# First full kernel: gated FFN with per-batch LoRA, followed by an int4-dequantized projection with bias and residual, in raw Bass with hand-placed SBUF and split float32r matmuls

A Trainium2 kernel in raw Bass, reviewed for correctness before it was run.

## The reference

~~~python
import numpy as np
import jax
import jax.numpy as jnp
def _softmax(x, axis=-1):
    return jax.nn.softmax(x, axis=axis)
def _gelu(x):
    return jax.nn.gelu(x, approximate=True)
def _silu(x):
    return jax.nn.silu(x)
def _sigmoid(x):
    return jax.nn.sigmoid(x)
def _layernorm(x, axis=-1, eps=1e-05):
    m = jnp.mean(x, axis=axis, keepdims=True)
    v = jnp.var(x, axis=axis, keepdims=True)
    return (x - m) / jnp.sqrt(v + eps)
def _scatter_add(tgt, idx, src, axis=0):
    return tgt.at[idx].add(src)
def _segment_sum(src, seg, n):
    return jax.ops.segment_sum(src, seg, n)
kernel_name = 'mk_adaln_ffn_d1_seqx_r8_f11693'
def setup_inputs(seed: int=0):
    np.random.seed(seed)
    _w = jnp.asarray
    def _rec_inputs():
        import jax
        import jax.numpy as jnp
        _rk = jax.random.key(seed)
        x = 7.22e-05 + 1 * jax.random.normal(jax.random.fold_in(_rk, 1), (8, 128, 512), jnp.float32)
        _lenS = 128 - jax.random.randint(jax.random.fold_in(_rk, 7), (8,), 0, max(1, 128 // 4) + 1, jnp.int32)
        _lenS2 = 128 - jax.random.randint(jax.random.fold_in(_rk, 8), (8,), 0, max(1, 128 // 4) + 1, jnp.int32)
        itok_B_2_6 = jax.random.randint(jax.random.fold_in(_rk, 11), (8,), 2, 7, jnp.int32)
        return (x, itok_B_2_6)
    x, itok_B_2_6 = _rec_inputs()
    def _L0_cond_setup():
        import jax, jax.numpy as jnp
        import numpy as np
        B, N, H, F = (4, 64, 512, 1376)
        L, R, RANK = (1, 16, 16)
        SCALE = 0.5
        key = jax.random.key(seed)
        ks = jax.random.split(key, 12)
        nrm = lambda k, shape, fan: jax.random.normal(k, shape, jnp.float32) * fan ** (-0.5)
        inp = {'x': jax.random.normal(ks[0], (B, N, H), jnp.float32), 'W_gate': nrm(ks[1], (F, H), H), 'W_up': nrm(ks[2], (F, H), H), 'W_down': nrm(ks[3], (H, F), F), 'A_gate': nrm(ks[4], (L, R, RANK, H), H), 'B_gate': nrm(ks[5], (L, R, F, RANK), RANK), 'A_up': nrm(ks[6], (L, R, RANK, H), H), 'B_up': nrm(ks[7], (L, R, F, RANK), RANK), 'A_down': nrm(ks[8], (L, R, RANK, F), F), 'B_down': nrm(ks[9], (L, R, H, RANK), RANK), 'lora_indices': jax.random.randint(ks[10], (B,), 0, R), 'layer_idx': 0}
        return inp
    _L0_cond_all = _L0_cond_setup()
    _L0_cond_in = {k: v for k, v in _L0_cond_all.items() if k in ('W_gate', 'W_up', 'W_down', 'A_gate', 'B_gate', 'A_up', 'B_up', 'A_down', 'B_down')}
    del _L0_cond_all
    def _L0_ffn_setup():
        import jax, jax.numpy as jnp
        import numpy as np
        GROUP_SIZE = 128
        def dequantize_int4(weight_q, scale, zero_point, group_size):
            out_f, in_f = weight_q.shape
            n_groups = in_f // group_size
            w = weight_q.astype(jnp.float32).reshape(out_f, n_groups, group_size)
            w = (w - zero_point[:, :, None]) * scale[:, :, None]
            return w.reshape(out_f, in_f)
        key = jax.random.key(seed)
        k1, k2, k3, k4, k5 = jax.random.split(key, 5)
        B, S, D_IN, D_OUT = (2, 256, 512, 512)
        n_groups = D_IN // GROUP_SIZE
        x = jax.random.normal(k1, (B, S, D_IN), dtype=jnp.float32)
        weight_q = jax.random.randint(k2, (D_OUT, D_IN), 0, 16, dtype=jnp.int32)
        scale = jax.random.uniform(k3, (D_OUT, n_groups), dtype=jnp.float32, minval=0.001, maxval=0.02)
        zero_point = jax.random.uniform(k4, (D_OUT, n_groups), dtype=jnp.float32, minval=0.0, maxval=15.0)
        bias = jax.random.normal(k5, (D_OUT,), dtype=jnp.float32)
        return {'x': x, 'weight_q': weight_q, 'scale': scale, 'zero_point': zero_point, 'bias': bias}
    _L0_ffn_all = _L0_ffn_setup()
    _L0_ffn_in = {k: v for k, v in _L0_ffn_all.items() if k in ('weight_q', 'scale', 'zero_point', 'bias')}
    del _L0_ffn_all
    return {'x': x, 'itok_B_2_6': itok_B_2_6, 'L0_cond_W_gate': _L0_cond_in['W_gate'], 'L0_cond_W_up': _L0_cond_in['W_up'], 'L0_cond_W_down': _L0_cond_in['W_down'], 'L0_cond_A_gate': _L0_cond_in['A_gate'], 'L0_cond_B_gate': _L0_cond_in['B_gate'], 'L0_cond_A_up': _L0_cond_in['A_up'], 'L0_cond_B_up': _L0_cond_in['B_up'], 'L0_cond_A_down': _L0_cond_in['A_down'], 'L0_cond_B_down': _L0_cond_in['B_down'], 'L0_ffn_weight_q': _L0_ffn_in['weight_q'], 'L0_ffn_scale': _L0_ffn_in['scale'], 'L0_ffn_zero_point': _L0_ffn_in['zero_point'], 'L0_ffn_bias': _L0_ffn_in['bias']}
def reference(x, itok_B_2_6, L0_cond_W_gate, L0_cond_W_up, L0_cond_W_down, L0_cond_A_gate, L0_cond_B_gate, L0_cond_A_up, L0_cond_B_up, L0_cond_A_down, L0_cond_B_down, L0_ffn_weight_q, L0_ffn_scale, L0_ffn_zero_point, L0_ffn_bias):
    import jax
    import jax.numpy as jnp
    def _L0_cond_ref(x, W_gate, W_up, W_down, A_gate, B_gate, A_up, B_up, A_down, B_down, lora_indices, layer_idx):
        import jax, jax.numpy as jnp
        import numpy as np
        B, N, H, F = (4, 64, 512, 1376)
        L, R, RANK = (1, 16, 16)
        SCALE = 0.5
        def lora_add(base, inp, A, B):
            Ab = A[layer_idx][lora_indices]
            Bb = B[layer_idx][lora_indices]
            t = jnp.einsum('bri,bni->bnr', Ab, inp)
            return base + jnp.einsum('bor,bnr->bno', Bb, t) * SCALE
        gate = lora_add(jnp.einsum('bnh,fh->bnf', x, W_gate), x, A_gate, B_gate)
        up = lora_add(jnp.einsum('bnh,fh->bnf', x, W_up), x, A_up, B_up)
        act = jax.nn.silu(gate) * up
        down = lora_add(jnp.einsum('bnf,hf->bnh', act, W_down), act, A_down, B_down)
        return down
    def _L0_ffn_ref(x, weight_q, scale, zero_point, bias):
        import jax, jax.numpy as jnp
        import numpy as np
        GROUP_SIZE = 128
        def dequantize_int4(weight_q, scale, zero_point, group_size):
            out_f, in_f = weight_q.shape
            n_groups = in_f // group_size
            w = weight_q.astype(jnp.float32).reshape(out_f, n_groups, group_size)
            w = (w - zero_point[:, :, None]) * scale[:, :, None]
            return w.reshape(out_f, in_f)
        w = dequantize_int4(weight_q, scale, zero_point, GROUP_SIZE).astype(x.dtype)
        return jnp.einsum('bsi,oi->bso', x, w) + bias
    x = x + _L0_ffn_ref(_L0_cond_ref(x, L0_cond_W_gate, L0_cond_W_up, L0_cond_W_down, L0_cond_A_gate, L0_cond_B_gate, L0_cond_A_up, L0_cond_B_up, L0_cond_A_down, L0_cond_B_down, itok_B_2_6, 0), L0_ffn_weight_q, L0_ffn_scale, L0_ffn_zero_point, L0_ffn_bias)
    return x
_drawn_inputs = setup_inputs
def setup_inputs(seed=0):
    import zlib
    import numpy as np
    out = dict(_drawn_inputs(seed))
    spreads = {}
    factors = {}
    for name, (base, spread) in spreads.items():
        noise = np.random.default_rng([zlib.crc32(name.encode()), seed]).standard_normal(out[name].shape)
        drawn = base * np.exp(spread * noise) if base else spread * noise
        out[name] = jnp.asarray(drawn.astype(out[name].dtype))
    for name, factor in factors.items():
        out[name] = (out[name] * factor).astype(out[name].dtype)
    return out
~~~

## The kernel

A first version; none has passed the check yet.

The kernel computes x + dequant_linear(LoRA-FFN(x)) for 8 batches of 128 tokens in one launch. It keeps near-fp32 accuracy by splitting every matmul operand into a float32r high part and a float32r remainder, and it stacks the LoRA terms onto the main accumulations. The feature axis F is cut into eleven tiles by a strided mapping, so that 32x32 DVE transposes give the layout the matmuls need. One arena is overlaid by phase, and semaphores order SP, ACT, DVE, PE and Pool through a two-slot pipeline.

~~~python
from contextlib import ExitStack
import concourse.bass as bass
from concourse import mybir
F32 = mybir.dt.float32
F32R = mybir.dt.float32r
I32 = mybir.dt.int32
ALU = mybir.AluOpType
ACT = mybir.ActivationFunctionType
P = 128
Q = 32
NB, T, H, F, R = 8, 128, 512, 1376, 16
NT = NB * T
HALF = NT // 2
KT = H // P
FB = F // Q
FT = -(-FB // 4)
FQ = FT * Q
F3 = 3 * FQ
LAST = F - F3
NL = LAST // Q
KL = 3 * Q
PAIRS = NB // 2
PT = 2 * T
LORA_SCALE = 0.5
PROLOGUE_TILES = 2
def adaln_ffn(nc, x, idx, w_gate, w_up, w_down, a_gate, b_gate, a_up, b_up, a_down, b_down,
              wq, scale, zero_point, bias, out):
    gu_w = (w_gate, w_up)
    gu_a = (a_gate, a_up)
    gu_b = (b_gate, b_up)
    x_flat = x.rearrange("b t h -> (b t) h")
    out_flat = out.rearrange("b t h -> (b t) h")
    idx_row = idx.rearrange("(a b) -> a b", a=1)
    with ExitStack() as ctx:
        size = 212736
        arena = ctx.enter_context(nc.sbuf_tensor("arena", [P, size // 4], F32))
        base = nc.sbuf_base - size
        base = (base + 31) // 32 * 32
        places = {}
        top = [0]
        def room(name, nbytes):
            places[name] = base + top[0]
            top[0] += nbytes
            assert top[0] <= size, (name, top[0])
        def at(name, place, shape, dt=F32, plus=0):
            return nc.alloc_sbuf_tensor_at(name, shape, dt, offset=places[place] + plus)
        room("tokens", 2 * KT * NT * 4)
        room("act", 2 * FT * NT * 4)
        room("wring", 2 * 2 * 2 * KT * P * 4)
        room("wx", 2 * 2 * KT * P * 4)
        room("wy", 2 * KT * P * 4)
        room("temps", 4 * HALF * 4)
        room("by", 2 * FQ * 4 * 4)
        room("bhl", 2 * 2 * P * 4)
        room("sring", 2 * PAIRS * 2 * P * 4)
        room("ady", PAIRS * FQ * 4)
        room("adring", 2 * 2 * P * 4)
        room("tstack", 2 * NT * 4)
        room("wd0", 2 * (FT - 1) * P * 4 + PAIRS * 2 * P * 4)
        room("mask", PT * 4)
        room("sz", 2 * 4 * KT * 4)
        xt_hi = at("xt_hi", "tokens", [P, KT, NT], F32R)
        xt_lo = at("xt_lo", "tokens", [P, KT, NT], F32R, KT * NT * 4)
        dt_hi = at("dt_hi", "tokens", [P, KT, NT], F32R)
        dt_lo = at("dt_lo", "tokens", [P, KT, NT], F32R, KT * NT * 4)
        act_hi = at("act_hi", "act", [P, FT, NT], F32R)
        act_lo = at("act_lo", "act", [P, FT, NT], F32R, FT * NT * 4)
        early = 2 * NT * 4
        x_in = at("x_in", "act", [P, NT // Q, P], F32, early)
        x_tr = at("x_tr", "act", [P, KT, NT], F32, early + 16384)
        a_in = at("a_in", "act", [P, 2, H], F32, early + 32768)
        low = FT * NT * 4 + early
        b_in = at("b_in", "act", [P, 2, 2, FB * R], F32, low)
        a_hi = at("a_hi", "act", [P, KT, PAIRS, 2, Q], F32R, low + 11264)
        a_lo = at("a_lo", "act", [P, KT, PAIRS, 2, Q], F32R, low + 11264 + 4096)
        ad_in = at("ad_in", "act", [P, PAIRS, FQ], F32, low + 11264 + 8192)
        ident = at("ident", "act", [P, P], F32, low + 11264 + 8192 + 5632)
        a_perm = at("a_perm", "act", [P, 2, KT, P], F32, low + 11264 + 8192 + 5632 + 512)
        w_in = at("w_in", "wx", [P, 2, 2, 4, P])
        w_tr = at("w_tr", "wy", [P, 2, KT, P])
        w_hi = at("w_hi", "wring", [P, 2, 2, KT, P], F32R)
        w_lo = at("w_lo", "wring", [P, 2, 2, KT, P], F32R, 2 * 2 * KT * P * 4)
        silu = at("silu", "temps", [P, 2, HALF])
        actf = at("actf", "temps", [P, 2, HALF], F32, 2 * HALF * 4)
        b_tr = at("b_tr", "by", [P, 2, 4 * FQ])
        b_hi = at("b_hi", "bhl", [P, 2, P], F32R)
        b_lo = at("b_lo", "bhl", [P, 2, P], F32R, 2 * P * 4)
        b_stack = at("b_stack", "sring", [P, 2, PAIRS, 2, P], F32R)
        ad_tr = at("ad_tr", "ady", [P, PAIRS, FT, Q])
        ad_parts = at("ad_parts", "adring", [P, 2, 2, 2, 2, Q], F32R)
        t_stack = at("t_stack", "tstack", [P, 2, NT], F32R)
        bd_tr = at("bd_tr", "tstack", [P, PAIRS, KT, P])
        bd_in = at("bd_in", "wd0", [P, PAIRS, 2, 4, KT * R])
        t_val = at("t_val", "wd0", [P, 2, PT], F32, 8192)
        t_hi = at("t_hi", "wd0", [P, 2, PT], F32R, 8192 + 2048)
        t_lo = at("t_lo", "wd0", [P, 2, PT], F32R, 8192 + 4096)
        mask = at("mask_t", "mask", [P, PT])
        wd_in = at("wd_in", "by", [P, 4, FQ])
        wd_tr = at("wd_tr", "by", [P, FT, P], F32, 4 * FQ * 4)
        part = (FT - 1) * P * 4
        wd_hi = [at(f"wd_hi{s}", p, [P, FT - 1, P], F32R) for s, p in enumerate(("wd0", "wring"))]
        wd_lo = [at(f"wd_lo{s}", p, [P, FT - 1, P], F32R, part) for s, p in enumerate(("wd0", "wring"))]
        wl_hi = [at(f"wl_hi{s}", p, [P, PAIRS, P], F32R, 2 * part) for s, p in enumerate(("wd0", "wring"))]
        wl_lo = [at(f"wl_lo{s}", p, [P, PAIRS, P], F32R, 2 * part + PAIRS * P * 4)
                 for s, p in enumerate(("wd0", "wring"))]
        td_a = at("td_a", "wy", [P, HALF])
        td_b = at("td_b", "wy", [P, HALF], F32, HALF * 4)
        wq_int = at("wq_int", "temps", [P, 16, P], I32)
        wq_val = at("wq_val", "temps", [P, 16, P], F32)
        wq_tr = at("wq_tr", "wy", [P, 2, H])
        wq_hi = at("wq_hi", "tstack", [P, KT, H], F32R)
        wq_lo = at("wq_lo", "sring", [P, KT, H], F32R)
        scale_t = at("scale_t", "sz", [P, 16])
        zero_t = at("zero_t", "sz", [P, 16], F32, 64)
        bias_t = at("bias_t", "bhl", [P, H])
        res = at("res", "wx", [P, 4, H])
        def bank(name):
            return ctx.enter_context(nc.psum_tensor(name, [P, HALF], F32))
        gate_ps = [bank(f"gate_ps{h}") for h in range(2)]
        up_ps = [bank(f"up_ps{h}") for h in range(2)]
        td_ps = [bank(f"td_ps{h}") for h in range(2)]
        down_ps = [bank(f"down_ps{h}") for h in range(2)]
        a_ps = td_ps
        t_ps = down_ps
        y_ps = gate_ps + up_ps
        def sem(name):
            return ctx.enter_context(nc.semaphore(name))
        x_landed = [sem(f"x_landed{c}") for c in range(4)]
        w_landed = [sem(f"w_landed{s}") for s in range(2)]
        a_landed, b_landed, ad_landed, bd_landed = (sem(n + "_landed") for n in ("a", "b", "ad", "bd"))
        stack_landed = [sem(f"stack_landed{s}") for s in range(2)]
        t_landed = [sem(f"t_landed{h}") for h in range(2)]
        wd_landed, wq_landed, sz_landed, bias_landed = (sem(n) for n in ("wd_l", "wq_l", "sz_l", "bias_l"))
        res_landed = [sem(f"res_landed{s}") for s in range(4)]
        out_stored = [sem(f"out_stored{s}") for s in range(4)]
        consts = sem("consts")
        mask_made = sem("mask_made")
        x_tred, x_hied, x_loed = sem("x_tred"), sem("x_hied"), sem("x_loed")
        a_permuted = sem("a_permuted")
        a_tred, a_hied, a_loed = sem("a_tred"), sem("a_hied"), sem("a_loed")
        w_tred, w_hied, w_loed = sem("w_tred"), sem("w_hied"), sem("w_loed")
        b_tred, b_hied, b_loed = sem("b_tred"), sem("b_hied"), sem("b_loed")
        ad_tred, ad_hied, ad_loed = sem("ad_tred"), sem("ad_hied"), sem("ad_loed")
        bd_tred = sem("bd_tred")
        t_done, t_hied, t_loed = sem("t_done"), sem("t_hied"), sem("t_loed")
        bank_read = sem("bank_read")
        unit_done = sem("unit_done")
        silu_done, act_done, act_hied, act_loed = (sem(n) for n in ("silu_done", "act_done", "act_hied", "act_loed"))
        td_used = sem("td_used")
        td_done, td_copied, td_summed, td_masked, td_hied, td_loed = (
            sem(n) for n in ("td_done", "td_copied", "td_summed", "td_masked", "td_hied", "td_loed"))
        wd_tred, wd_hied, wd_loed = sem("wd_tred"), sem("wd_hied"), sem("wd_loed")
        down_done, down_hied = sem("down_done"), sem("down_hied")
        wq_zeroed, wq_scaled = sem("wq_zeroed"), sem("wq_scaled")
        wq_tred, wq_hied, wq_loed = sem("wq_tred"), sem("wq_hied"), sem("wq_loed")
        biased = sem("biased")
        y_done, y_added = sem("y_done"), sem("y_added")
        block = ctx.enter_context(nc.Block())
        W_DMAS = 2 * 4 * 2
        W_LAST_DMAS = 2 * 4
        STACK_DMAS = PAIRS * 3
        T_DMAS = 2 * 2 * 3
        def peeled(j):
            return j, j // 2 + 1, j % 2
        def in_loop(i, step):
            return i * 2 + PROLOGUE_TILES + step, i + 2 + step // 2, step % 2
        ROUNDS = (FT - 1 - PROLOGUE_TILES) // 2
        @block.sync
        def _(sp):
            def load_x(c):
                rows = x_flat[c * PT:(c + 1) * PT, :].rearrange("(b r) (q c) -> q r b c", r=Q, q=4)
                for q in range(4):
                    sp.dma_start(x_in[q * Q:(q + 1) * Q, c * 8:(c + 1) * 8, :], rows[q]).then_inc(x_landed[c], 16)
            def load_w(j, slot, last=False):
                for g in range(2):
                    three = gu_w[g][0:F3, :].rearrange("(a r j) (q c) -> q r a j c", a=3, r=Q, q=4)
                    four = gu_w[g][F3:F, :].rearrange("(r j) (q c) -> q r j c", r=Q, q=4)
                    for q in range(4):
                        rows = slice(q * Q, (q + 1) * Q)
                        sp.dma_start(w_in[rows, slot, g, 0:3, :], three[q, :, :, j, :]).then_inc(w_landed[slot], 16)
                        if not last:
                            sp.dma_start(w_in[rows, slot, g, 3, :], four[q, :, j, :]).then_inc(w_landed[slot], 16)
            def move_stack(tile):
                j, use, slot = tile
                sp.wait_ge(b_loed, j + 1)
                for p in range(PAIRS):
                    for s, src in enumerate((b_hi, b_hi, b_lo)):
                        sp.dma_start(b_stack[s * Q:(s + 1) * Q, slot, p, :, :].bitcast(F32),
                                     src[p * Q:(p + 1) * Q, :, :].bitcast(F32)).then_inc(stack_landed[slot], 16)
            def move_t(h):
                sp.wait_ge(t_loed, h + 1)
                for p in range(2):
                    for g in range(2):
                        for s, src in enumerate((t_hi, t_lo, t_hi)):
                            rows = slice((2 * p + g) * Q, (2 * p + g + 1) * Q)
                            cols = slice(h * HALF + p * PT, h * HALF + (p + 1) * PT)
                            sp.dma_start(t_stack[s * Q:(s + 1) * Q, g, cols].bitcast(F32),
                                         src[rows, h, :].bitcast(F32)).then_inc(t_landed[h], 16)
            load_x(0)
            load_w(0, 0)
            load_x(1)
            load_x(2)
            load_x(3)
            load_w(1, 1)
            ids = [sp.value_load(idx_row[0:1, b:b + 1], min_val=0, max_val=R - 1) for b in range(NB)]
            for b in range(NB):
                rows = slice(b % 2 * R, b % 2 * R + R)
                for q in range(4):
                    n = FQ if q < 3 else LAST
                    sp.dma_start(ad_in[q * Q + b % 2 * R:q * Q + b % 2 * R + R, b // 2, 0:n],
                                 a_down[0, ids[b], :, q * FQ:q * FQ + n]).then_inc(ad_landed, 16)
            move_t(0)
            move_stack(peeled(0))
            move_t(1)
            for b in range(NB):
                sp.dma_start(bd_in[3 * Q:P, b // 2, b % 2, :, :],
                             b_down[0, ids[b]].rearrange("(q r t) c -> r q (t c)", q=4, r=Q)).then_inc(bd_landed, 16)
            for q in range(4):
                for src, dst in ((scale, scale_t), (zero_point, zero_t)):
                    sp.dma_start(dst[q * Q:(q + 1) * Q, :], src.rearrange("(b r) g -> g r b", r=Q)[q],
                                 allow_slow_non_contiguous=True).then_inc(sz_landed, 16)
            def period(tile, after):
                j, use, slot = tile
                sp.wait_ge(w_tred, j * 2 + 2)
                load_w(j + 2, slot)
                move_stack(after)
            for j in range(PROLOGUE_TILES):
                period(peeled(j), peeled(j + 1))
            with sp.Fori(0, ROUNDS - 1) as i:
                for step in range(2):
                    period(in_loop(i, step), in_loop(i, step + 1))
            period_j = FT - 3
            sp.wait_ge(w_tred, 2 * period_j + 2)
            load_w(FT - 1, period_j % 2, last=True)
            move_stack(peeled(FT - 2))
            move_stack(peeled(FT - 1))
            def load_wd(t):
                wd_rows = w_down.rearrange("(q r t) f -> t r q f", q=4, r=Q)[t]
                if t:
                    sp.wait_ge(wd_tred, t)
                for q in range(4):
                    n = FQ if q < 3 else LAST
                    sp.dma_start(wd_in[q * Q:(q + 1) * Q, :, 0:n],
                                 wd_rows[:, :, q * FQ:q * FQ + n]).then_inc(wd_landed, 16)
            load_wd(0)
            load_wd(1)
            sp.wait_ge(act_loed, 2 * FT)
            for q in range(4):
                sp.dma_start(wq_int[q * Q:(q + 1) * Q, :, :],
                             wq.rearrange("(b r) (q c) -> q r b c", r=Q, q=4)[q]).then_inc(wq_landed, 16)
            sp.dma_start(bias_t[:, :], bias.rearrange("(a n) -> a n", a=1).broadcast_to([P, H])).then_inc(bias_landed, 16)
            def load_res(n):
                if n >= 4:
                    sp.wait_ge(out_stored[n % 4], 16 * (n // 4))
                sp.dma_start(res[:, n % 4, :], x_flat[n * P:(n + 1) * P, :]).then_inc(res_landed[n % 4], 16)
            for n in range(4):
                load_res(n)
            load_wd(2)
            load_wd(3)
            for n in range(NB):
                sp.wait_ge(y_added, n + 1)
                sp.dma_start(out_flat[n * P:(n + 1) * P, :], res[:, n % 4, :]).then_inc(out_stored[n % 4], 16)
                if n + 4 < NB:
                    load_res(n + 4)
            for s in range(4):
                sp.wait_ge(out_stored[s], 16 * (NB // 4))
        @block.gpsimd
        def _(pool):
            nc.gpsimd.memset(ident[:, :], 0.0).then_inc(consts, 1)
            nc.gpsimd.memset(mask[0:Q, :], LORA_SCALE).then_inc(consts, 1)
            pool.wait_ge(consts, 2)
            nc.gpsimd.affine_select(out=ident[:, :], in_=ident[:, :], compare_op=ALU.not_equal, fill=1.0, base=0,
                                    pattern=[[-1, P]], channel_multiplier=1).then_inc(consts, 1)
            nc.gpsimd.affine_select(out=mask[0:Q, 0:T], in_=mask[0:Q, 0:T], compare_op=ALU.is_ge, fill=0.0,
                                    base=R - 1, pattern=[[0, T]], channel_multiplier=-1).then_inc(consts, 1)
            nc.gpsimd.affine_select(out=mask[0:Q, T:PT], in_=mask[0:Q, T:PT], compare_op=ALU.is_ge, fill=0.0,
                                    base=-R, pattern=[[0, T]], channel_multiplier=1).then_inc(consts, 1)
            pool.wait_ge(bias_landed, 16)
            for n in range(NB):
                pool.wait_ge(res_landed[n % 4], 16 * (n // 4 + 1))
                nc.gpsimd.tensor_tensor(res[:, n % 4, :], res[:, n % 4, :], bias_t[:, :], ALU.add).then_inc(biased, 1)
        @block.scalar
        def _(act):
            ids = [act.value_load(idx_row[0:1, b:b + 1], min_val=0, max_val=R - 1) for b in range(NB)]
            for g in range(2):
                for b in range(NB):
                    act.dma_start(a_in[b * R:(b + 1) * R, g, :], gu_a[g][0, ids[b]]).then_inc(a_landed, 16)
            for b in range(NB):
                rows = slice(b // 2 * Q, (b // 2 + 1) * Q)
                for g in range(2):
                    src = gu_b[g][0, ids[b]]
                    act.dma_start(b_in[rows, g, b % 2, 0:3 * FT * R].rearrange("p (q c) -> p q c", q=3),
                                  src[0:F3, :].rearrange("(q r j) c -> r q (j c)", q=3, r=Q)).then_inc(b_landed, 16)
                    act.dma_start(b_in[rows, g, b % 2, 3 * FT * R:FB * R],
                                  src[F3:F, :].rearrange("(r j) c -> r (j c)", r=Q)).then_inc(b_landed, 16)
            def x_part(c):
                act.wait_ge(x_tred, c + 1)
                cols = slice(c * PT, (c + 1) * PT)
                nc.scalar.copy(xt_hi[:, :, cols], x_tr[:, :, cols]).then_inc(x_hied, 1)
            def w_part(tile, quads=4):
                j, use, slot = tile
                for g in range(2):
                    act.wait_ge(w_tred, j * 2 + (g + 1))
                    nc.scalar.copy(w_hi[:, slot, g, :, 0:quads * Q], w_tr[:, g, :, 0:quads * Q]).then_inc(w_hied, 1)
            def b_part(j, quads=4):
                src = b_tr[:, :, :].rearrange("p g (q j r) -> p g q j r", q=4, j=FT) if quads == 4 else None
                if quads == 4:
                    src = src[:, :, :, j, :]
                    for g in range(2):
                        last = nc.scalar.copy(b_hi[:, g, :].rearrange("p (q r) -> p q r", q=4), src[:, g])
                else:
                    src = b_tr[:, :, 0:F3].rearrange("p g (q j r) -> p g q j r", q=3, j=FT)[:, :, :, j, :]
                    for g in range(2):
                        last = nc.scalar.copy(b_hi[:, g, 0:KL].rearrange("p (q r) -> p q r", q=3), src[:, g])
                last.then_inc(b_hied, 1)
            def ad_part(j, slot, rows=P):
                last = nc.scalar.copy(ad_parts[0:rows, slot, :, :, 0, :],
                                      ad_tr[0:rows, :, j, :].rearrange("p (h a) r -> p h a r", h=2))
                last.then_inc(ad_hied, 1)
            def evacuate(j):
                for h in range(2):
                    act.wait_ge(unit_done, j * 2 + (h + 1))
                    nc.scalar.activation(silu[:, h, :], gate_ps[h][:, :], ACT.Silu).then_inc(silu_done, 1)
                    act.wait_ge(act_done, j * 2 + (h + 1))
                    nc.scalar.copy(act_hi[:, j, h * HALF:(h + 1) * HALF], actf[:, h, :]).then_inc(act_hied, 1)
            def evacuate_last():
                j = FT - 1
                for h in range(2):
                    act.wait_ge(unit_done, 2 * j + h + 1)
                    nc.scalar.activation(silu[0:KL, h, :], gate_ps[h][0:KL, :], ACT.Silu).then_inc(silu_done, 1)
                    act.wait_ge(act_done, 2 * j + h + 1)
                    nc.scalar.copy(act_hi[0:KL, j, h * HALF:(h + 1) * HALF], actf[0:KL, h, :]).then_inc(act_hied, 1)
            act.wait_ge(a_landed, 2 * NB * 16)
            for g in range(2):
                nc.scalar.copy(a_perm[:, g, :, :].rearrange("p k (q r) -> p q k r", q=4),
                               a_in[:, g, :].rearrange("p (q k r) -> p q k r", q=4, k=KT)).then_inc(a_permuted, 1)
            x_part(0)
            x_part(1)
            w_part(peeled(0))
            for g in range(2):
                act.wait_ge(a_tred, g + 1)
                nc.scalar.copy(a_hi[:, :, :, g, :],
                               a_ps[g][:, :].rearrange("p (k a c) -> p k a c", k=KT, a=PAIRS)).then_inc(a_hied, 1)
            act.wait_ge(bank_read, 1)
            nc.scalar.copy(t_hi[:, 0, :], t_val[:, 0, :]).then_inc(t_hied, 1)
            act.wait_ge(b_tred, 2)
            b_part(0)
            x_part(2)
            x_part(3)
            act.wait_ge(bank_read, 2)
            nc.scalar.copy(t_hi[:, 1, :], t_val[:, 1, :]).then_inc(t_hied, 1)
            act.wait_ge(ad_tred, 1)
            def period(tile, after, quads=4):
                j, use, slot = tile
                nj, nuse, nslot = after
                if not isinstance(j, int) or j >= 2:
                    act.wait_ge(td_used, j - 1)
                ad_part(j, slot)
                if not isinstance(j, int) or j >= 1:
                    act.wait_ge(unit_done, j * 2)
                w_part(after, quads)
                act.wait_ge(stack_landed[slot], use * (16 * STACK_DMAS))
                b_part(nj, quads)
                evacuate(j)
            for j in range(PROLOGUE_TILES):
                period(peeled(j), peeled(j + 1))
            with act.Fori(0, ROUNDS - 1) as i:
                for step in range(2):
                    period(in_loop(i, step), in_loop(i, step + 1))
            period(peeled(FT - 3), peeled(FT - 2))
            period(peeled(FT - 2), peeled(FT - 1), 3)
            def wd_part(t):
                act.wait_ge(wd_tred, t + 1)
                s = t % 2
                nc.scalar.copy(wl_hi[s][3 * Q:P, :, :], bd_tr[3 * Q:P, :, t, :])
                nc.scalar.copy(wl_hi[s][0:KL, :, :],
                               wd_tr[0:KL, FT - 1:FT, :].broadcast_to([KL, PAIRS, P]))
                nc.scalar.copy(wd_hi[s][:, :, :], wd_tr[:, 0:FT - 1, :]).then_inc(wd_hied, 1)
            act.wait_ge(td_used, FT - 2)
            ad_part(FT - 1, (FT - 1) % 2, KL)
            wd_part(0)
            evacuate_last()
            for h in range(2):
                act.wait_ge(td_done, h + 1)
                if h:
                    act.wait_ge(td_loed, 1)
                for p in range(2):
                    cols = slice(p * PT, (p + 1) * PT)
                    nc.scalar.copy(td_a[3 * Q:P, cols], td_ps[h][2 * p * Q:(2 * p + 1) * Q, cols])
                    last = nc.scalar.copy(td_b[3 * Q:P, cols], td_ps[h][(2 * p + 1) * Q:(2 * p + 2) * Q, cols])
                last.then_inc(td_copied, 1)
                act.wait_ge(td_masked, h + 1)
                nc.scalar.copy(act_hi[3 * Q:P, FT - 1, h * HALF:(h + 1) * HALF], td_a[3 * Q:P, :]).then_inc(td_hied, 1)
            def down_part(t):
                for h in range(2):
                    act.wait_ge(down_done, 2 * t + h + 1)
                    nc.scalar.copy(dt_hi[:, t, h * HALF:(h + 1) * HALF], down_ps[h][:, :]).then_inc(down_hied, 1)
            for t in range(KT - 1):
                wd_part(t + 1)
                down_part(t)
            for t in range(KT):
                act.wait_ge(wq_tred, t + 1)
                nc.scalar.copy(wq_hi[:, t, :], wq_tr[:, t % 2, :]).then_inc(wq_hied, 1)
            down_part(KT - 1)
        @block.vector
        def _(dve):
            SUB = ALU.subtract
            def x_transpose(c):
                dve.wait_ge(x_landed[c], 4 * 16)
                for k in range(KT):
                    last = nc.vector.transpose(x_tr[:, k, c * PT:(c + 1) * PT].rearrange("p (b r) -> p b r", r=Q),
                                               x_in[:, c * 8:(c + 1) * 8, k * Q:(k + 1) * Q])
                last.then_inc(x_tred, 1)
            def x_part(c):
                dve.wait_ge(x_hied, c + 1)
                cols = slice(c * PT, (c + 1) * PT)
                nc.vector.tensor_tensor(xt_lo[:, :, cols], x_tr[:, :, cols], xt_hi[:, :, cols].bitcast(F32),
                                        SUB).then_inc(x_loed, 1)
            def w_transpose(tile, quads=4):
                j, use, slot = tile
                dve.wait_ge(w_landed[slot], use * (16 * W_DMAS) if quads == 4
                            else (use - 1) * 16 * W_DMAS + 16 * W_LAST_DMAS)
                for g in range(2):
                    nc.vector.transpose(
                        w_tr[:, g, :, 0:quads * Q].rearrange("p k (a r) -> p a k r", r=Q),
                        w_in[:, slot, g, 0:quads, :].rearrange("p a (k r) -> p a k r", r=Q)).then_inc(w_tred, 1)
            def w_part(tile, quads=4):
                j, use, slot = tile
                for g in range(2):
                    dve.wait_ge(w_hied, j * 2 + (g + 1))
                    m = quads * Q
                    nc.vector.tensor_tensor(w_lo[:, slot, g, :, 0:m], w_tr[:, g, :, 0:m],
                                            w_hi[:, slot, g, :, 0:m].bitcast(F32), SUB).then_inc(w_loed, 1)
            def b_part(j, quads=4):
                dve.wait_ge(b_hied, j + 1)
                m = quads * Q
                for g in range(2):
                    src = b_tr[:, g, 0:quads * FQ].rearrange("p (q j r) -> p q j r", q=quads, j=FT)[:, :, j, :]
                    last = nc.vector.tensor_tensor(b_lo[:, g, 0:m].rearrange("p (q r) -> p q r", q=quads), src,
                                                   b_hi[:, g, 0:m].rearrange("p (q r) -> p q r", q=quads).bitcast(F32),
                                                   SUB)
                last.then_inc(b_loed, 1)
            def ad_part(j, slot, rows=P):
                dve.wait_ge(ad_hied, j + 1)
                nc.vector.tensor_tensor(ad_parts[0:rows, slot, :, :, 1, :],
                                        ad_tr[0:rows, :, j, :].rearrange("p (h a) r -> p h a r", h=2),
                                        ad_parts[0:rows, slot, :, :, 0, :].bitcast(F32), SUB).then_inc(ad_loed, 1)
            def evacuate(j, rows=P):
                for h in range(2):
                    dve.wait_ge(silu_done, j * 2 + (h + 1))
                    nc.vector.tensor_tensor(actf[0:rows, h, :], up_ps[h][0:rows, :], silu[0:rows, h, :],
                                            ALU.mult).then_inc(act_done, 1)
                    dve.wait_ge(act_hied, j * 2 + (h + 1))
                    cols = slice(h * HALF, (h + 1) * HALF)
                    nc.vector.tensor_tensor(act_lo[0:rows, j, cols], actf[0:rows, h, :],
                                            act_hi[0:rows, j, cols].bitcast(F32), SUB).then_inc(act_loed, 1)
            def t_mask(h):
                dve.wait_ge(t_done, h + 1)
                for p in range(2):
                    rows = slice(2 * p * Q, 2 * (p + 1) * Q)
                    last = nc.vector.tensor_tensor(t_val[rows, h, :], t_ps[h][rows, p * PT:(p + 1) * PT],
                                                   mask[rows, :], ALU.mult)
                last.then_inc(bank_read, 1)
            def t_part(h):
                dve.wait_ge(t_hied, h + 1)
                nc.vector.tensor_tensor(t_lo[:, h, :], t_val[:, h, :], t_hi[:, h, :].bitcast(F32),
                                        SUB).then_inc(t_loed, 1)
            x_transpose(0)
            w_transpose(peeled(0))
            x_transpose(1)
            x_part(0)
            w_part(peeled(0))
            x_part(1)
            for g in range(2):
                dve.wait_ge(a_hied, g + 1)
                nc.vector.tensor_tensor(a_lo[:, :, :, g, :],
                                        a_ps[g][:, :].rearrange("p (k a c) -> p k a c", k=KT, a=PAIRS),
                                        a_hi[:, :, :, g, :].bitcast(F32), SUB).then_inc(a_loed, 1)
            dve.wait_ge(consts, 5)
            for q in range(1, 4):
                last = nc.vector.tensor_copy(mask[q * Q:(q + 1) * Q, :], mask[0:Q, :])
            last.then_inc(mask_made, 1)
            dve.wait_ge(mask_made, 1)
            dve.wait_ge(b_landed, NB * 2 * 2 * 16)
            for g in range(2):
                nc.vector.transpose(b_tr[:, g, 0:F].rearrange("p (b r) -> p b r", r=Q),
                                    b_in[:, g, :, :].rearrange("p e (b c) -> p b e c", c=R)).then_inc(b_tred, 1)
            t_mask(0)
            t_part(0)
            b_part(0)
            for c in (2, 3):
                x_transpose(c)
            for c in (2, 3):
                x_part(c)
            t_mask(1)
            t_part(1)
            dve.wait_ge(ad_landed, NB * 4 * 16)
            for a in range(PAIRS):
                nc.vector.transpose(ad_tr[0:KL, a, :, :], ad_in[0:KL, a, :].rearrange("p (r j) -> p j r", j=FT))
                last = nc.vector.transpose(ad_tr[KL:P, a, 0:NL, :],
                                           ad_in[KL:P, a, 0:LAST].rearrange("p (r j) -> p j r", j=NL))
            last.then_inc(ad_tred, 1)
            def period(tile, after, quads=4):
                j, use, slot = tile
                ad_part(j, slot)
                w_transpose(after, quads)
                w_part(after, quads)
                b_part(after[0], quads)
                evacuate(j)
            period(peeled(0), peeled(1))
            dve.wait_ge(bd_landed, NB * 16)
            dve.wait_ge(t_landed[1], 16 * T_DMAS)
            for a in range(PAIRS):
                for t in range(KT):
                    last = nc.vector.transpose(
                        bd_tr[KL:P, a, t, :].rearrange("p (q r) -> p q r", q=4),
                        bd_in[KL:P, a, :, :, t * R:(t + 1) * R].rearrange("p e q c -> p q e c"))
            last.then_inc(bd_tred, 1)
            period(peeled(1), peeled(2))
            with dve.Fori(0, ROUNDS - 1) as i:
                for step in range(2):
                    period(in_loop(i, step), in_loop(i, step + 1))
            period(peeled(FT - 3), peeled(FT - 2))
            period(peeled(FT - 2), peeled(FT - 1), 3)
            def wd_transpose(t):
                dve.wait_ge(wd_landed, (t + 1) * 4 * 16)
                if t:
                    dve.wait_ge(wd_loed, t)
                if t == 1:
                    dve.wait_ge(unit_done, 2 * FT)
                if t >= 2:
                    dve.wait_ge(down_done, 2 * (t - 1))
                for q in range(4):
                    cols = slice(q * Q, (q + 1) * Q)
                    nc.vector.transpose(wd_tr[0:KL, :, cols], wd_in[0:KL, q, :].rearrange("p (r j) -> p j r", j=FT))
                    last = nc.vector.transpose(wd_tr[KL:P, 0:NL, cols],
                                               wd_in[KL:P, q, 0:LAST].rearrange("p (r j) -> p j r", j=NL))
                last.then_inc(wd_tred, 1)
            def wd_part(t):
                s = t % 2
                dve.wait_ge(wd_hied, t + 1)
                nc.vector.tensor_tensor(wl_lo[s][KL:P, :, :], bd_tr[KL:P, :, t, :],
                                        wl_hi[s][KL:P, :, :].bitcast(F32), SUB)
                nc.vector.tensor_tensor(wl_lo[s][0:KL, :, :], wd_tr[0:KL, FT - 1:FT, :].broadcast_to([KL, PAIRS, P]),
                                        wl_hi[s][0:KL, :, :].bitcast(F32), SUB)
                nc.vector.tensor_tensor(wd_lo[s][:, :, :], wd_tr[:, 0:FT - 1, :], wd_hi[s][:, :, :].bitcast(F32),
                                        SUB).then_inc(wd_loed, 1)
            ad_part(FT - 1, (FT - 1) % 2, KL)
            wd_transpose(0)
            wd_part(0)
            evacuate(FT - 1, KL)
            for h in range(2):
                dve.wait_ge(td_copied, h + 1)
                nc.vector.tensor_tensor(td_a[KL:P, :], td_a[KL:P, :], td_b[KL:P, :], ALU.add).then_inc(td_summed, 1)
                dve.wait_ge(td_summed, h + 1)
                for p in range(2):
                    cols = slice(p * PT, (p + 1) * PT)
                    last = nc.vector.tensor_tensor(td_a[KL:P, cols], td_a[KL:P, cols], mask[KL:P, :], ALU.mult)
                last.then_inc(td_masked, 1)
                dve.wait_ge(td_hied, h + 1)
                cols = slice(h * HALF, (h + 1) * HALF)
                nc.vector.tensor_tensor(act_lo[KL:P, FT - 1, cols], td_a[KL:P, :],
                                        act_hi[KL:P, FT - 1, cols].bitcast(F32), SUB).then_inc(td_loed, 1)
            def down_part(t):
                for h in range(2):
                    dve.wait_ge(down_hied, 2 * t + h + 1)
                    cols = slice(h * HALF, (h + 1) * HALF)
                    nc.vector.tensor_tensor(dt_lo[:, t, cols], down_ps[h][:, :], dt_hi[:, t, cols].bitcast(F32),
                                            SUB).then_inc(bank_read, 1)
            for t in range(KT - 1):
                wd_transpose(t + 1)
                wd_part(t + 1)
                if t == KT - 2:
                    dve.wait_ge(wq_landed, 4 * 16)
                    dve.wait_ge(sz_landed, 2 * 4 * 16)
                    nc.vector.tensor_tensor(wq_val[:, :, :], wq_int[:, :, :],
                                            zero_t[:, :].unsqueeze(2).broadcast_to([P, 16, P]), SUB).then_inc(wq_zeroed, 1)
                    dve.wait_ge(wq_zeroed, 1)
                    nc.vector.tensor_tensor(wq_val[:, :, :], wq_val[:, :, :],
                                            scale_t[:, :].unsqueeze(2).broadcast_to([P, 16, P]), ALU.mult).then_inc(wq_scaled, 1)
                down_part(t)
            dve.wait_ge(wq_scaled, 1)
            for t in range(KT):
                nc.vector.transpose(wq_tr[:, t % 2, :].rearrange("p (b r) -> p b r", r=Q),
                                    wq_val[:, :, :].rearrange("p b (r t) -> p b r t", t=KT)[:, :, :, t]).then_inc(wq_tred, 1)
                dve.wait_ge(wq_hied, t + 1)
                nc.vector.tensor_tensor(wq_lo[:, t, :], wq_tr[:, t % 2, :], wq_hi[:, t, :].bitcast(F32),
                                        SUB).then_inc(wq_loed, 1)
            down_part(KT - 1)
            for n in range(NB):
                dve.wait_ge(y_done, n + 1)
                dve.wait_ge(biased, n + 1)
                nc.vector.tensor_tensor(res[:, n % 4, :], y_ps[n % 4][:, :], res[:, n % 4, :], ALU.add).then_inc(y_added, 1)
        @block.tensor
        def _(pe):
            mm = nc.tensor.matmul
            def project_t(h):
                pe.wait_ge(x_hied, 2 * h + 2)
                pe.wait_ge(x_loed, 2 * h + 2)
                if h == 0:
                    pe.wait_ge(a_hied, 2)
                    pe.wait_ge(a_loed, 2)
                cols = slice(h * HALF, (h + 1) * HALF)
                n = 0
                for w, v in ((a_hi, xt_hi), (a_hi, xt_lo), (a_lo, xt_hi)):
                    for k in range(KT):
                        last = mm(t_ps[h][:, :], w[:, k, 2 * h:2 * h + 2, :, :], v[:, k, cols],
                                  start=n == 0, stop=n == 3 * KT - 1)
                        n += 1
                last.then_inc(t_done, 1)
            def gate_up(tile, h, m=P):
                j, use, slot = tile
                if not isinstance(j, int) or j > 0:
                    pe.wait_ge(act_done, j * 2 + (h - 1))
                else:
                    pe.wait_ge(a_loed, 2)
                cols = slice(h * HALF, (h + 1) * HALF)
                banks = (gate_ps[h], up_ps[h])
                products = [(w, v, k) for w, v in ((w_hi, xt_hi), (w_hi, xt_lo), (w_lo, xt_hi)) for k in range(KT)]
                for g in range(2):
                    pe.wait_ge(w_hied, j * 2 + (g + 1))
                    for n, (w, v, k) in enumerate(products[:-1]):
                        if n == 2 * KT:
                            pe.wait_ge(w_loed, j * 2 + (g + 1))
                        mm(banks[g][0:m, :], w[:, slot, g, k, 0:m], v[:, k, cols], start=n == 0, stop=False)
                pe.wait_ge(stack_landed[slot], use * (16 * STACK_DMAS))
                pe.wait_ge(t_landed[h], 16 * T_DMAS)
                w, v, k = products[-1]
                for g in range(2):
                    for p in range(2):
                        toks = slice(h * HALF + p * PT, h * HALF + (p + 1) * PT)
                        mm(banks[g][0:m, p * PT:(p + 1) * PT], b_stack[0:KL, slot, 2 * h + p, g, 0:m],
                           t_stack[0:KL, g, toks], start=False, stop=False, skip_group_check=True)
                    last = mm(banks[g][0:m, :], w[:, slot, g, k, 0:m], v[:, k, cols], start=False, stop=True)
                last.then_inc(unit_done, 1)
            def project_act(j, slot, h, rows=P, first=False, last_tile=False):
                pe.wait_ge(act_loed, j * 2 + (h + 1))
                pe.wait_ge(ad_loed, j + 1)
                cols = slice(h * HALF, (h + 1) * HALF)
                w = ad_parts[0:rows, slot, h, :, :, :]
                mm(td_ps[h][:, :], w, act_hi[0:rows, j, cols], start=first, stop=False, skip_group_check=True)
                last = mm(td_ps[h][:, :], w, act_lo[0:rows, j, cols], start=False, stop=last_tile,
                          skip_group_check=True)
                if last_tile:
                    last.then_inc(td_done, 1)
                elif h == 1:
                    last.then_inc(td_used, 1)
            pe.wait_ge(consts, 3)
            for g in range(2):
                pe.wait_ge(a_permuted, g + 1)
                for k in range(KT):
                    last = nc.tensor.transpose(
                        a_ps[g][:, k * P:(k + 1) * P],
                        a_perm[:, g, k, :], ident[:, :])
                last.then_inc(a_tred, 1)
            for h in range(2):
                project_t(h)
                gate_up(peeled(0), h)
            for h in range(2):
                gate_up(peeled(1), h)
                project_act(0, 0, h, first=True)
            with pe.Fori(0, ROUNDS) as i:
                for step in range(2):
                    tile = in_loop(i, step)
                    for h in range(2):
                        gate_up(tile, h)
                        project_act(i * 2 + (PROLOGUE_TILES + step - 1), (step + 1) % 2, h)
            for h in range(2):
                gate_up(peeled(FT - 1), h, KL)
                project_act(FT - 2, (FT - 2) % 2, h)
            for h in range(2):
                project_act(FT - 1, (FT - 1) % 2, h, rows=KL, last_tile=True)
            with pe.Fori(0, KT // 2) as i:
                for s in range(2):
                    for h in range(2):
                        group = i * 4 + (2 * s + h)
                        cols = slice(h * HALF, (h + 1) * HALF)
                        pe.wait_ge(wd_loed, i * 2 + (s + 1))
                        pe.wait_ge(bank_read, group + 1)
                        products = [(w, v, j) for w, v in ((wd_hi, act_hi), (wd_hi, act_lo), (wd_lo, act_hi))
                                    for j in range(FT - 1)]
                        for n, (w, v, j) in enumerate(products[:-1]):
                            mm(down_ps[h][:, :], w[s][:, j, :], v[:, j, cols], start=n == 0, stop=False)
                        pe.wait_ge(td_loed, h + 1)
                        for p in range(2):
                            toks = slice(h * HALF + p * PT, h * HALF + (p + 1) * PT)
                            for w, v in ((wl_hi, act_hi), (wl_hi, act_lo), (wl_lo, act_hi)):
                                mm(down_ps[h][:, p * PT:(p + 1) * PT], w[s][:, 2 * h + p, :],
                                   v[:, FT - 1, toks], start=False, stop=False, skip_group_check=True)
                        w, v, j = products[-1]
                        last = mm(down_ps[h][:, :], w[s][:, j, :], v[:, j, cols], start=False, stop=True)
                        last.then_inc(down_done, 1)
            pe.wait_ge(wq_loed, KT)
            for n in range(NB):
                pe.wait_ge(bank_read, 2 + 2 * KT - 1 + n // (NB // 2))
                if n >= 4:
                    pe.wait_ge(y_added, n - 3)
                toks = slice(n * P, (n + 1) * P)
                c = 0
                for v, w in ((dt_hi, wq_hi), (dt_hi, wq_lo), (dt_lo, wq_hi)):
                    for t in range(KT):
                        last = mm(y_ps[n % 4][:, :], v[:, t, toks], w[:, t, :], start=c == 0, stop=c == 3 * KT - 1)
                        c += 1
                last.then_inc(y_done, 1)
_INS = ['x', 'itok_B_2_6', 'L0_cond_W_gate', 'L0_cond_W_up', 'L0_cond_W_down', 'L0_cond_A_gate', 'L0_cond_B_gate',
        'L0_cond_A_up', 'L0_cond_B_up', 'L0_cond_A_down', 'L0_cond_B_down', 'L0_ffn_weight_q', 'L0_ffn_scale',
        'L0_ffn_zero_point', 'L0_ffn_bias']
_OUT = ((NB, T, H), 'float32')
def kernel(**inputs):
    import numpy as _np
    import concourse.bacc as _bacc
    from concourse import mybir as _mybir
    from concourse.bass_utils import run_bass_kernel_spmd as _run
    nc = _bacc.Bacc("TRN2", target_bir_lowering=False, num_devices=1)
    arrays, args = {}, []
    for name in _INS:
        a = _np.ascontiguousarray(inputs[name])
        arrays[f"in_{name}"] = a
        args.append(nc.dram_tensor(f"in_{name}", a.shape, _mybir.dt.from_np(a.dtype), kind="ExternalInput").ap())
    out = nc.dram_tensor("out_y", _OUT[0], _mybir.dt.from_np(_np.dtype(_OUT[1])), kind="ExternalOutput").ap()
    adaln_ffn(nc, *args, out)
    r = _run(nc, [arrays], core_ids=[0])
    return r.results[0]["out_y"]
~~~

## The check

The check is the build for the chip, then a run in the instruction-level simulator with its race detector on. The run must end, and the outputs must be finite and agree with the reference within bounds. The ways it can end:

A. it passes
B. a data race: two accesses to the same memory (SBUF, PSUM or DRAM) that nothing orders, a PSUM bank conflict among them
C. a semaphore race: a wait that different increments can meet, or an increment or clear that is not ordered with a wait and can change what the wait sees
D. deadlock or hang: instructions wait on each other for ever, whether the build finds the cycle, the simulator stops, or the run times out
E. NaN or inf turns up in an output or on the way
F. wrong values: finite, but they differ from the reference by more than the check allows
G. a read of memory that was never written or still holds another tile's data, or an access out of bounds
H. the build refuses the kernel: no space, an operand or instruction that the hardware rules do not allow, or a check of the builder such as low-precision accumulation
I. the chip stops the program with an error

## The review, before the run

**Space and overlays.** The rooms sum to 212608 bytes, under `size = 212736`, with 128 bytes to spare for rounding the base up to 32.
- `x_in`, `x_tr` and `a_in` cover exactly `act_hi` tiles 2–10. ACT first writes tile 2 after an `act_done` that follows every DVE read of `x_in` and `x_tr`. `a_in` is read only by ACT.
- `b_in`, `a_hi`, `a_lo`, `ad_in`, `ident` and `a_perm` lie under `act_lo` tiles 2–9. DVE reaches them after `t_mask(1)` saw `t_done` 2, so PE has finished with them.
- `wd_in` and `wd_tr` replace `b_tr`. SP loads after `move_stack(peeled(FT - 1))` waited `b_loed` 11, and DVE waited `b_hied` before that.
- `wq_int`, `bias_t` and `res` load after `act_loed >= 22`, which follows the last uses of `actf`, `silu`, the `b_hi`/`b_lo` DMAs and `w_in`.
- `bd_tr` uses partitions 96–127 of `tstack`; `t_stack` uses 0–95.
- `wd_hi[1]` in `wring` is held back by DVE's `unit_done` 22.

**Rings, trip by trip.** The loops give j = 2..7 on SP, ACT and DVE (three trips) and j = 2..9 on PE (four trips). The peeled periods complete 0..10.
- `w_hi` for tile j+1 is written after `unit_done >= 2j`, so tile j-1 is finished on PE.
- `b_stack` inherits the same guard through `b_hied` and `b_loed`. `b_hi` is rewritten only after `stack_landed` of tile j.
- `ad_parts` for tile j waits `td_used >= j-1`, so project_act(j-2) is done.
- `load_w(j + 2, slot)` waits `w_tred >= 2j+2`.

**Counts.**
- `w_landed` rises by 256 per use. For tile 10 the target is 5·256 + 128 = 1408, matching eight DMAs.
- `stack_landed` rises by 192 per use, `t_landed` reaches 192, `b_landed` and `ad_landed` reach 512, and `sz_landed` reaches 128.
- `bank_read` goes 2 + 8 = 10. Down group 2t+h needs group+1, and the y stage needs 9 then 10. All match.
- No engine semaphore has two incrementing engines. No DMA semaphore takes a later batch before the earlier wait has passed.

**Deadlock.** In the prologue PE needs `t_landed[0]` and the first stack. SP issues those in the order DVE produces `t_loed` 1, `b_loed` 1 and `t_loed` 2. In the tail `load_wd(3)` needs `wd_tred` 3, which needs `down_done` 2, which does not depend on anything SP issues later. ACT and DVE walk the tail in the same order. No cycle was found.

**PSUM.** Eight tensors fill eight banks. Partial-width LoRA matmuls run with `start=False` inside a bank already opened at full width, so no second start clears the bits, which is the hazard the Trainium skill's PSUM page describes. ACT and DVE reads of one bank are chained (`a_hied`, `down_hied`), and PE re-entry waits `a_loed`, `act_done`, `bank_read` or `y_added`.

**Same-engine read after write.** The Trainium skill's Vector engine page says program order alone is not enough. Here `mask_made`, `td_summed`, `wq_zeroed` and `wq_scaled` are waited on, and DVE's other cases pass through an ACT round trip.

**Layouts.**
- x and gate/up share h = q·128+k·32+r.
- Features map as a·352+r·11+j, or 1056+r·10+j in the last quarter, alike for W, B, A_down and W_down.
- Down output and `wq_tr` both use q·128+r·4+t.
- Tile 10 joins 96 feature rows with 32 LoRA rows. The unwritten block 10 of quadrant 3 is never read.
- The mask holds 0.5 in the right half of each pair.

**Numerics.** Three split products per main matmul and all four for `td_ps` keep the error near fp32. Dequantization is done in fp32.

**Least trust.** The builder's acceptance of unusual operands is not fully settled by the code. The `b_tr` transpose has output [P,43,32] against input `"p e (b c) -> p b e c"` [P,43,2,16], and the `bd_tr` transpose is similar. The bitcast DMAs into float32r stacks and the run-time indices in rearranged views are also unusual. Element counts and 32-wide blocks agree, so the data would be right if they are accepted.

A 70%, B 6%, C 3%, D 3%, E 1%, F 5%, G 2%, H 9%, I 1%.

Forecast: A

## The result

The version passed the check.

## Why

The pass shows that the build accepted the kernel, that the run ended, that the race detector was quiet and that the outputs were within bounds. The reasons below come from the code. No earlier version or partial run is shown, so each consequence of a slip is not run.

**Weight ring.** ACT rewrites a `w_hi` slot for tile j+1 only after `act.wait_ge(unit_done, j * 2)`, which means PE has finished tile j-1. DVE's `w_lo` follows through `w_hied`. That wait is not the sole guard: the last `unit_done` wait in `evacuate(j - 1)` already asks for the same count, so moving this one below `w_part(after, quads)` would not by itself open a race. Some wait of that strength has to stand before the copy.

**Loop split.** `ROUNDS` is (11-1-2)//2 = 4. PE runs four trips, tiles 2 to 9. SP, ACT and DVE run three trips, j = 2 to 7, and peel 8 and 9 because they work ahead. Cutting PE's loop to `ROUNDS - 1` would leave tiles 8 and 9 uncomputed and other engines waiting on `unit_done`.

**Short last tile.** Tile 10 has use 6 in slot 0. Five full loads give 5·256 = 1280, and eight more DMAs give 1408. The expression `(use - 1) * 16 * W_DMAS + 16 * W_LAST_DMAS` asks for exactly that. The plain `use * (16 * W_DMAS)` would ask for 1536 and never be met.

**PSUM groups.** In `gate_up` the half-width LoRA matmuls run `start=False` between a full-width `start=n == 0` and a full-width `stop=True`. A starting matmul clears the written bits of the whole bank on the quadrants it writes. A second start on half the columns would overwrite the sum in its own half, and the next matmul onto the other half (the second LoRA matmul, or the closing one if the second LoRA matmul started) would overwrite there instead of adding.

**Bank reuse.** `bank_read` is raised twice by `t_mask` and eight times by DVE's `down_part`, ten in all. Down groups 0 to 7 need 1 to 8. The final projection needs 9 for n < 4 and 10 for the rest. A target of 8 would let token tiles 0 to 3 start before the last `dt_lo` of their half was written.

**Scratch for td.** `td_a` and `td_b` serve both halves. `act.wait_ge(td_loed, 1)` holds ACT's second fill until DVE has read the first. DVE's add and mask are separated by `dve.wait_ge(td_summed, h + 1)`, so that read-after-write does not rest on program order.

**Overlays.** The slot-1 down weights lie over `w_hi` and `w_lo`: `wd_hi[1]` over `w_hi`, `wd_lo[1]` over the end of `w_hi` and the start of `w_lo`, `wl_hi[1]` and `wl_lo[1]` over `w_lo`. DVE waits `unit_done` 22 before it raises `wd_tred` 2, and ACT writes only after that. The slot-0 down weights lie over `bd_in`, `t_val`, `t_hi` and `t_lo`: `wd_hi[0]` over `bd_in`, `wd_lo[0]` over the end of `bd_in` and `t_val`, `wl_hi[0]` over `t_hi`, `wl_lo[0]` over `t_lo`. ACT writes the high parts after `wd_tred` 1, which DVE raises long after its waits on `bd_landed` and `t_landed[1]`, and DVE writes the low parts after `wd_hied` 1. `t_landed[0]` is waited on by PE before the first `unit_done`. `wq_hi` covers `t_stack` and `bd_tr`. ACT writes it after `wq_tred`, which DVE raises after `wd_part(3)`.

**Layout.** Features 0 to 1055 sit at a·352+r·11+j and the last 320 at 1056+r·10+j. The `four` view, the `b_in` tail load and the `j=NL` transposes agree on the 10-step. Using 11 in one of them would be refused or would pair wrong features.

**Numbers.** Each main product uses hi·hi, hi·lo and lo·hi. `ad_parts` carries both parts as columns, and both are multiplied by `act_hi` and `act_lo`.

The evidence gives only a pass: neither the error margin nor the slack of any wait is shown.

## On a chip

The pass does not show the chip's accuracy for `ACT.Silu`, which the Trainium skill's page on ScalarE activation LUTs describes as a piecewise cubic approximation whose error should be measured if it matters. Nothing shown compares the simulator's float32r rounding, on which the hi/lo splits depend, with the chip's. Run time on a chip is also open.

## The review in hindsight

The forecast of A was right. What decided it was counting with real numbers: j = 2..7 against 2..9 for the loops, 1408 for the short tile, and `bank_read` from 2 to 10 against the needs of the down groups and the final projection. Following the prologue in SP's own order, `t_loed` 1, `b_loed` 1, `t_loed` 2, closed the prologue's part of the deadlock question; the tail was followed separately.

The place named as deserving least trust, acceptance of the block-transpose views, the bitcast DMAs and the run-time indices, was a fair residual doubt that reading could not fully close. The pass settles it for this build and simulator.

The overlay list has real gaps. It left out the reuse of `wd0`, where the slot-0 down weights replace `bd_in`, `t_val`, `t_hi` and `t_lo`. It also left out `wq_hi` over `bd_tr`: it noted only that `bd_tr` and `t_stack` use different partitions, while `wq_hi` takes all 128. Both are safe through `wd_tred` and `wq_tred`, but the review's text did not close them. It also did not list `dt_hi` and `dt_lo` over `xt_hi` and `xt_lo` (ordered through `down_done`), `td_a`, `td_b` and `wq_tr` over `w_tr`, or `wq_lo` over `b_stack` (written after DVE's `unit_done` 22).

## What to carry to other kernels

When one arena is overlaid by phase, list every pair of tensors that share bytes, and for each pair find what puts the last accesses to the old tensor, DMA reads included, before the first new writer (here waits; where one instruction reads the old tensor and writes the new one in place, as with `wq_int` and `wq_val`, its own read needs none). When a short last tile changes the number of DMAs, recompute the semaphore target as full uses plus the short one. When partial-width matmuls join an open PSUM group, check that only the first full-width matmul starts it, because a start clears the written bits of the whole bank on its quadrants.
